# A change to a kernel

A Trainium2 kernel in Tile. Each change is traced through the code before it is run; then its result is given, and at the end why.

## The inputs

From the reference program:

~~~python
kernel_name = 'mk_xattn_ffn_d1_seqx_r4_a1f975'
~~~

The reference program's inputs, by name, type and shape:

~~~text
x: float32 [4, 512, 512]
ctx_1024: float32 [4, 512, 256]
L0_xattn_Wq: float32 [512, 512]
L0_xattn_bq: float32 [512]
L0_xattn_Wk: float32 [256, 512]
L0_xattn_bk: float32 [512]
L0_xattn_Wv: float32 [256, 512]
L0_xattn_bv: float32 [512]
L0_xattn_Wkv_dca: float32 [256, 1024]
L0_xattn_bkv_dca: float32 [1024]
L0_xattn_qn_w: float32 [32]
L0_xattn_qn_b: float32 [32]
L0_xattn_kn_w: float32 [32]
L0_xattn_kn_b: float32 [32]
L0_xattn_kn_dca_w: float32 [32]
L0_xattn_kn_dca_b: float32 [32]
L0_xattn_Wo: float32 [512, 512]
L0_xattn_bo: float32 [512]
L0_ffn_gate_w: float32 [64, 512]
L0_ffn_w_gate: float32 [64, 352, 512]
L0_ffn_w_up: float32 [64, 352, 512]
L0_ffn_w_down: float32 [64, 512, 352]
L0_ffn_sh_gate: float32 [704, 512]
L0_ffn_sh_up: float32 [704, 512]
L0_ffn_sh_down: float32 [512, 704]
~~~

## The kernel

This version passes the check below. Parts that the changes do not touch are left out, as marked.

~~~python
from contextlib import ExitStack
import concourse.bass as bass
import concourse.tile as tile
from concourse import mybir
from concourse.masks import make_identity, make_upper_triangular
from concourse._compat import with_exitstack
F32 = mybir.dt.float32
I32 = mybir.dt.int32
U32 = mybir.dt.uint32
AF = mybir.ActivationFunctionType
ALU = mybir.AluOpType
AX = mybir.AxisListType
P = 128
B, S, D = 4, 512, 512
SC, KD = 512, 256
DCA = 16
SM = SC - DCA
H, HD = 16, 32
NT = B * S // P
TB = S // P
NC = D // P
E, F, TOPK = 64, 352, 6
CAP = 2 * ((B * S * TOPK + E - 1) // E)
CT = CAP // P
NCOL = E * CT
Q = 32
NSLOT = E * CAP
FS = 704
FC = [(0, 128), (128, 128), (256, 96)]
FSC = [(i * P, min(P, FS - i * P)) for i in range((FS + P - 1) // P)]
SCALE = HD ** -0.5
LN_EPS, QK_EPS = 1e-5, 1e-6
WIDTHS = (160, 192, 224, 256, CAP)
HALF = P // 2
BEFORE = 2
FAR = float(1 << 20)
@with_exitstack
def xattn_moe_kernel(ctx, tc, a, out):
    nc = tc.nc
    const = ctx.enter_context(tc.tile_pool(name="const", bufs=1))
    keep = ctx.enter_context(tc.tile_pool(name="keep", bufs=1))
    dram = ctx.enter_context(tc.tile_pool(name="dram", bufs=1, space=bass.MemoryType.DRAM))
    h2_d = dram.tile([B * S, D], F32, name="h2_d")
    h2T_d = dram.tile([D, B * S], F32, name="h2T_d")
    list_d = [dram.tile([NSLOT, 1], I32, name=f"list_d{k}") for k in range(TOPK)]
    eo_d = dram.tile([NSLOT, D], F32, name="eo_d")
    acc = keep.tile([P, NT, D], F32, name="acc")
    ident = const.tile([P, P], F32, name="ident")
    make_identity(nc, ident)
    before = const.tile([P, P], F32, name="before")
    mhalf = const.tile([P, H], F32, name="mhalf")
    nc.gpsimd.memset(mhalf, -0.5)
    less_mean = const.tile([P, P], F32, name="less_mean")
    nc.gpsimd.memset(less_mean, 0.0)
    for r in range(NC):
        nc.gpsimd.memset(less_mean[r * HD:(r + 1) * HD, r * HD:(r + 1) * HD], -1.0 / HD)
    nc.gpsimd.tensor_tensor(less_mean, less_mean, ident, ALU.add)
    ones = const.tile([P, P], F32, name="ones")
    nc.gpsimd.memset(ones, 1.0)
    make_upper_triangular(nc, before, val=1.0, diag=False)
    expert_id = const.tile([P, E], F32, name="expert_id")
    nc.gpsimd.iota(expert_id, pattern=[[1, E]], base=0, channel_multiplier=0,
                   allow_small_or_imprecise_dtypes=True)
    token_id = const.tile([P, NT], I32, name="token_id")
    nc.gpsimd.iota(token_id, pattern=[[P, NT]], base=1, channel_multiplier=1)
    zero_i = const.tile([P, NCOL], I32, name="zero_i")
    nc.gpsimd.memset(zero_i, 0)
    slot_get = keep.tile([P, NT, TOPK], I32, name="slot_get")
    top_w = keep.tile([P, NT, TOPK], F32, name="top_w")
    taken = keep.tile([P, E], F32, name="taken")
    nc.gpsimd.memset(taken, 0.0)
    def layernorm_of(pool, src, tag):
        st = pool.tile([P, 6], F32, tag=tag + "_st", name=tag + "_st")
        nc.vector.bn_stats(st, src)
        mv = pool.tile([P, 2], F32, tag=tag + "_mv", name=tag + "_mv")
        nc.vector.bn_aggr(mv, st)
        ve = pool.tile([P, 1], F32, tag=tag + "_ve", name=tag + "_ve")
        nc.vector.tensor_scalar(ve, mv[:, 1:2], LN_EPS, None, ALU.add)
        r = pool.tile([P, 1], F32, tag=tag + "_r", name=tag + "_r")
        nc.gpsimd.tensor_tensor(r, ve, mhalf[:, :1], ALU.pow)
        return mv[:, 0:1], r
    slabs = ctx.enter_context(tc.tile_pool(name="slabs", bufs=8))
    def slab(*shape):
        n = 1
        for m in shape:
            n *= m
        names = "abc"[:len(shape)]
        return slabs.tile([P, NC * D], F32, tag="slab", name="slab")[:, :n].rearrange(
            f"p ({' '.join(names)}) -> p {' '.join(names)}", **dict(zip(names, shape)))
    sh_gu, sh_down = [], []
    def load_shared():
        for c in range(NC):
            sh_gu.append(slab(2 * FS))
            nc.sync.dma_start(sh_gu[-1], a["sh_guT"][c * P:(c + 1) * P, :])
        for f in range(0, len(FSC), 3):
            sh_down.append(slab(3, D))
            full = min(3, FS // P - f)
            nc.sync.dma_start(sh_down[-1][:, :full, :],
                              a["sh_downT"][f * P:(f + full) * P, :].rearrange("(c p) n -> p c n", p=P))
            if full < 3:
                nc.sync.dma_start(sh_down[-1][:FS % P, full, :], a["sh_downT"][(f + full) * P:, :])
    def shared(b, get):
        xT = slab(NC, S)
        nc.sync.dma_start(xT, h2T_d.rearrange("(c p) n -> p c n", p=P)[:, :, b * S:(b + 1) * S])
        yield
        hid = [get.hid() for _ in range(0, len(FSC), 3)]
        def product(dst, w0):
            for c in range(NC):
                nc.tensor.matmul(dst, sh_gu[c][:, w0:w0 + P], xT[:, c, :], start=c == 0, stop=c == NC - 1)
        for fc, (f0, fn) in enumerate(FSC):
            pg, pu = get.pair()
            product(pg, f0)
            if fn == P:
                product(pu, FS + FS % P + f0)
            else:
                pu = pg[fn:]
            yield
            sg = get.sg()
            nc.scalar.activation(sg[:fn], pg[:fn], AF.Silu)
            nc.vector.tensor_tensor(hid[fc // 3][:fn, fc % 3, :], sg[:fn], pu[:fn], ALU.mult)
            yield
        for m in range(TB):
            pd = get.pd()
            for fc, (f0, fn) in enumerate(FSC):
                nc.tensor.matmul(pd, hid[fc // 3][:fn, fc % 3, m * P:(m + 1) * P], sh_down[fc // 3][:fn, fc % 3, :],
                                 start=fc == 0, stop=fc == len(FSC) - 1)
            t = b * TB + m
            nc.vector.tensor_tensor(acc[:, t, :], pd, acc[:, t, :], ALU.add)
            yield
    swp = ctx.enter_context(tc.tile_pool(name="swp", bufs=1))
    lists = swp.tile([P, 2 * NCOL], I32, name="lists")
    kind_i = swp.tile([P, E], I32, name="kind_i")
    with ExitStack() as att:
        wts = att.enter_context(tc.tile_pool(name="wts", bufs=1))
        w2 = att.enter_context(tc.tile_pool(name="w2", bufs=2))
        small = att.enter_context(tc.tile_pool(name="small", bufs=4))
        ps_s = att.enter_context(tc.tile_pool(name="ps_s", bufs=2, space=bass.MemoryType.PSUM))
        ps_x = att.enter_context(tc.tile_pool(name="ps_x", bufs=2, space=bass.MemoryType.PSUM))
        ps_m = att.enter_context(tc.tile_pool(name="ps_m", bufs=1, space=bass.MemoryType.PSUM))
        ps_c = att.enter_context(tc.tile_pool(name="ps_c", bufs=1, space=bass.MemoryType.PSUM))
# ... lines 141 to 144 left out
        wo = wts.tile([P, NC, D], F32, name="wo")
        gate = wts.tile([P, NC, E], F32, name="gate")
        rows = {n: wts.tile([P, 1, D], F32, name=n) for n in ("bq", "bo")}
        rows.update((n, kv_rows[:, i]) for i, n in enumerate(("bk", "bv", "bkd", "bvd")))
        lnp = wts.tile([P, 6], F32, name="lnp")
        ydT = wts.tile([P, KD // P, B * DCA], F32, name="ydT")
        ys, xs = {}, {}
        def load_y(b, i):
            ys[b, i] = w2.tile([P, KD // P, P], F32, tag="yT", name="yT", bufs=6)
            nc.sync.dma_start(ys[b, i], a["ctxT"][b * SC // P + i])
        def load_x(t):
            xs[t] = w2.tile([P, NC, P], F32, tag="xT", name="xT")
            nc.sync.dma_start(xs[t], a["xT"][t])
        def load_residual(t):
            nc.sync.dma_start(acc[:, t, :], a["x"][t * P:(t + 1) * P, :])
        def load_w(dst, n):
            nc.sync.dma_start(dst, a[n].rearrange("(c p) n -> p c n", p=P))
        def load_row(n):
            nc.sync.dma_start(rows[n][:, 0, :], a[n].partition_broadcast(P))
        wqT = w2.tile([P, NC, SC], F32, tag="pr", name="pr")
        wksT = w2.tile([P, NC, SC], F32, tag="pr", name="pr").rearrange("p a b -> p (a b)").rearrange(
            "p (i c k) -> p i c k", i=2, c=NC)
        biasT = wts.tile([P, 3, NC], F32, name="biasT")
# ... lines 168 to 185 left out
        load_row("bo")
        for k in range(TOPK):
            nc.sync.dma_start(list_d[k].rearrange("(p c) o -> p (c o)", p=P), zero_i)
        load_residual(2)
# ... lines 190 to 192 left out
        def bank():
            return ps_x.tile([P, 512], F32, tag="x", name="x")
        def wide_bank():
            return ps_m.tile([P, 512], F32, tag="mm", name="mm")
        def transposes(src, n, m=P):
            tp = bank().rearrange("p (c n) -> p c n", n=P)
            for c in range(n):
                nc.tensor.transpose(tp[:, c, :m], src[:, c * P:(c + 1) * P], ident[:m, :m])
            return tp[:, :n, :m]
        def head_norm(put, ps, bias, j, rest, m=P, by=None, room=None):
            cen, sq = room or (w2.tile([P, D], F32, tag="hn_cen", name="hn_cen"),
                               w2.tile([P, D], F32, tag="hn_sq", name="hn_sq"))
            if by is None:
                nc.vector.tensor_tensor(cen[:m], ps[:m], bias[:m, 0, :], ALU.add)
            else:
                nc.vector.scalar_tensor_tensor(cen, ps, by, bias[:, 0, :], ALU.mult, ALU.add)
            if room:
                nc.scalar.activation(sq[:m], cen[:m], AF.Square)
            else:
                nc.gpsimd.tensor_tensor(sq[:m], cen[:m], cen[:m], ALU.mult)
            for _ in range(rest[0]):
                yield
            var = small.tile([P, H], F32, tag="hn_var", name="hn_var")
            nc.vector.tensor_reduce(var[:m], sq[:m].rearrange("p (h d) -> p h d", h=H), AX.X, ALU.add)
            nc.vector.tensor_scalar(var[:m], var[:m], 1.0 / HD, QK_EPS, ALU.mult, ALU.add)
            r = small.tile([P, H], F32, tag="hn_r", name="hn_r")
            nc.gpsimd.tensor_tensor(r[:m], var[:m], mhalf[:m], ALU.pow)
            if room:
                yield
            (nc.vector if room else nc.gpsimd).tensor_tensor(
                sq[:m].rearrange("p (h d) -> p h d", h=H), cen[:m].rearrange("p (h d) -> p h d", h=H),
                r[:m].unsqueeze(2).to_broadcast([m, H, HD]), ALU.mult)
# ... lines 225 to 227 left out
        def put_in(dst):
            return lambda tp, w, b: nc.scalar.activation(dst, tp, AF.Identity, bias=b, scale=w)
        def project(ps, lT, w, m=P, part=None):
            n = w.shape[1]
            for c in range(n) if part is None else range(part * n // 2, (part + 1) * n // 2):
                nc.tensor.matmul(ps[:m], lT[:, c, :], w[:, c, :], start=c == 0, stop=c == n - 1)
        vd = wts.tile([B * DCA, D], F32, name="vd")
        kTd = wts.tile([P, B, NC, NC * DCA], F32, name="kTd")
        nc.gpsimd.memset(kTd, 0.0)
        def put_tail_k(tp, w, b):
            for r in range(NC):
                at = slice(r * HD, (r + 1) * HD)
                nc.scalar.activation(kTd[at, :, :, r * DCA:(r + 1) * DCA],
                                     tp[at].rearrange("p g (b k) -> p b g k", b=B), AF.Identity, bias=b[at], scale=w[at])
        def context_tile(b, i, kT, kv):
# ... lines 243 to 250 left out
            project(pv, yT, wv)
            m = min(P, SM - i * P)
            nc.vector.tensor_tensor(kv[:m, i, :], pv[:m], rows["bv"][:m, 0, :], ALU.add)
            if m < P:
# ... lines 255 to 273 left out
        def tail_softmax(t, qT, made_tail):
            b = t // TB
            ps = bank()
            for g in range(NC):
                nc.tensor.matmul(ps[:, g * NC * DCA:(g + 1) * NC * DCA], qT[:, g, :], kTd[:, b, g, :],
                                 start=True, stop=True)
            s = ps[:, :H * DCA].rearrange("p (h k) -> p h k", h=H)
            nd = small.tile([P, H], F32, tag="nd", name="nd")
            nc.vector.tensor_reduce(nd, s, AX.X, ALU.max)
            pd, rd = made_tail[:2]
            nc.vector.tensor_tensor(pd, s, nd.unsqueeze(2).to_broadcast([P, H, DCA]), ALU.subtract)
            nc.scalar.activation(pd, pd, AF.Exp)
            yield
            nc.vector.tensor_reduce(rd, pd, AX.X, ALU.add)
            nc.vector.reciprocal(rd, rd)
        def scores(g, qT, kT):
            pss = []
            for r in range(NC):
                if r % 2 == 0:
                    pss.append(ps_s.tile([P, 2, SC], F32, tag="ps", name="ps"))
                nc.tensor.matmul(pss[-1][:, r % 2, :SM], qT[r * HD:(r + 1) * HD, g, :],
                                 kT[r * HD:(r + 1) * HD, g, :SM], start=True, stop=True)
            nm = small.tile([P, NC], F32, tag="nm", name="nm")
            return pss, nm
        def maximum(pss, nm, i):
            nc.vector.tensor_reduce(nm[:, 2 * i:2 * i + 2], pss[i][:, :, :SM], AX.X, ALU.max, negate=True)
        def exponentials(pr, pss, nm, sm, g, i):
            for r in (2 * i, 2 * i + 1):
                nc.scalar.activation(pr[:, r, :SM], pss[i][:, r % 2, :SM], AF.Exp, bias=nm[:, r:r + 1],
                                     accum_out=sm[:, g * NC + r:g * NC + r + 1])
        def mix_tail(pr, g, pd, rd, sm):
            hs = slice(g * NC, (g + 1) * NC)
            f = small.tile([P, NC], F32, tag="f", name="f")
            nc.vector.tensor_tensor(f, sm[:, hs], rd[:, hs], ALU.mult)
            nc.vector.tensor_tensor(pr[:, :, SM:], pd[:, hs, :], f.unsqueeze(2).to_broadcast([P, NC, DCA]),
                                    ALU.mult)
        def turned(pr, c):
            tp = bank().rearrange("p (h n) -> p h n", n=P)
            for r in range(NC):
                nc.tensor.transpose(tp[:, r, :], pr[:, r, c * P:(c + 1) * P], ident)
            return tp
        def copied(tp, engine):
            pT = w2.tile([P, NC, P], F32, tag="pT", name="pT", bufs=5)
            (engine.copy if engine is nc.scalar else engine.tensor_copy)(pT, tp)
            return pT
        def values(pc, g, c, pT, kv):
            for r in range(NC):
                h = g * NC + r
                nc.tensor.matmul(pc[r * HD:(r + 1) * HD, g, :], kv[:, c, h * HD:(h + 1) * HD], pT[:, r, :],
                                 start=c == 0, stop=c == SC // P - 1)
        def inverse_sums(sm):
            rs = small.tile([P, H], F32, tag="rs", name="rs")
            nc.vector.reciprocal(rs, sm)
            wide = w2.tile([P, H, HD], F32, tag="wide", name="wide", bufs=1)
            nc.gpsimd.tensor_copy(wide, rs.unsqueeze(2).to_broadcast([P, H, HD]))
            return wide
        def finish(t, pc, wide):
            pb = transposes(wide.rearrange("p h d -> p (h d)"), NC)
            rb = w2.tile([P, NC, P], F32, tag="rb", name="rb", bufs=1)
            nc.scalar.copy(rb, pb)
            cT = w2.tile([P, NC, P], F32, tag="cT", name="cT", bufs=1)
# ... lines 335 to 342 left out
            h2 = w2.tile([P, D], F32, tag="h2", name="h2")
# ... lines 344 to 348 left out
            hT = w2.tile([P, NC, P], F32, tag="hT", name="hT", bufs=1)
# ... lines 350 to 355 left out
            nm = small.tile([P, 1], F32, tag="r_nm", name="r_nm")
            nc.vector.tensor_reduce(nm, pl[:, :E], AX.X, ALU.max, negate=True)
            ex = small.tile([P, E], F32, tag="r_ex", name="r_ex")
            se = small.tile([P, 1], F32, tag="r_se", name="r_se")
# ... lines 360 to 362 left out
            top = small.tile([P, 8], F32, tag="r_top", name="r_top")
            nc.vector.max(top, ex)
            ti = small.tile([P, 8], U32, tag="r_ti", name="r_ti")
            nc.vector.max_index(ti, top, ex)
            tf = small.tile([P, 8], F32, tag="r_tf", name="r_tf")
            nc.vector.tensor_copy(tf, ti)
            hot = w2.tile([P, TOPK, E], F32, tag="r_hot", name="r_hot")
            nc.vector.tensor_tensor(hot, expert_id.unsqueeze(1).to_broadcast([P, TOPK, E]),
                                    tf[:, :TOPK].unsqueeze(2).to_broadcast([P, TOPK, E]), ALU.is_equal)
            goes = small.tile([P, E], F32, tag="r_goes", name="r_goes")
# ... lines 373 to 375 left out
            re = small.tile([P, 1], F32, tag="r_re", name="r_re")
            nc.vector.reciprocal(re, se)
            nc.vector.tensor_scalar(top[:, :TOPK], top[:, :TOPK], re, None, ALU.mult)
            ws = small.tile([P, 1], F32, tag="r_ws", name="r_ws")
            nc.vector.tensor_reduce(ws, top[:, :TOPK], AX.X, ALU.add)
            nc.vector.tensor_scalar(ws, ws, 1e-20, None, ALU.add)
            rw = small.tile([P, 1], F32, tag="r_rw", name="r_rw")
# ... lines 383 to 389 left out
            place = small.tile([P, TOPK], F32, tag="r_place", name="r_place")
            nc.vector.tensor_reduce(place, hot, AX.X, ALU.add)
            slot = small.tile([P, TOPK], F32, tag="r_slot", name="r_slot")
            nc.vector.scalar_tensor_tensor(slot, tf[:, :TOPK], float(CAP), place, ALU.mult, ALU.add)
            far = small.tile([P, TOPK], F32, tag="r_far", name="r_far")
            nc.vector.tensor_scalar(far, place, float(CAP), FAR, ALU.is_ge, ALU.mult)
            nc.vector.tensor_tensor(slot, slot, far, ALU.add)
            put = small.tile([P, TOPK], I32, tag="r_put", name="r_put")
            nc.vector.tensor_copy(put, slot)
            nc.vector.tensor_scalar(slot_get[:, t, :], slot, float(NSLOT - 1), None, ALU.min)
            has = small.tile([P, TOPK], F32, tag="r_has", name="r_has")
            nc.vector.tensor_scalar(has, slot, float(NSLOT), rw, ALU.is_lt, ALU.mult)
            nc.vector.tensor_tensor(top_w[:, t, :], top[:, :TOPK], has, ALU.mult)
            for k in range(TOPK):
                if k % 2 == 0:
                    yield
                nc.gpsimd.indirect_dma_start(
                    out=list_d[k][:, :],
                    out_offset=bass.IndirectOffsetOnAxis(ap=put[:, k:k + 1], axis=0),
                    in_=token_id[:, t:t + 1], in_offset=None,
                    bounds_check=NSLOT - 1, oob_is_err=False)
        def plan():
            rounds = [(r0, min(P, NCOL - r0)) for r0 in range(0, NCOL, P)]
            li = [w2.tile([P, TOPK, P], I32, tag="li", name="li") for _ in rounds]
            for l, (r0, rn) in zip(li, rounds):
                for k in range(TOPK):
                    nc.sync.dma_start(l[:rn, k, :], list_d[k].rearrange("(r p) o -> r (p o)", p=P)[r0:r0 + rn, :])
            total = bank()
            nc.tensor.matmul(total[:, :E], ones, taken, start=True, stop=True)
            over = swp.tile([P, len(WIDTHS) - 1, E], F32, name="over")
            for i, w in enumerate(WIDTHS[:-1]):
                nc.vector.tensor_scalar(over[:, i, :], total[:, :E], float(w), None, ALU.is_gt)
            kind_f = swp.tile([P, E], F32, name="kind_f")
# ... lines 423 to 425 left out
            lf = w2.tile([P, NC, P], F32, tag="pT", name="pT", bufs=5)
            for i, (r0, rn) in enumerate(rounds):
                nc.vector.tensor_reduce(lf[:rn, i, :], li[i][:rn].rearrange("p k n -> p n k"), AX.X, ALU.add)
            lx = w2.tile([P, NC, P], F32, tag="pT", name="pT", bufs=5)
            for i, (r0, rn) in enumerate(rounds):
                for h in range(2):
                    nc.vector.tensor_scalar(
# ... lines 433 to 435 left out
            tl = bank()[:, :2 * NCOL].rearrange("p (k r) -> p k r", k=2)
            for i, (r0, rn) in enumerate(rounds):
                for k in range(2):
                    nc.tensor.transpose(tl[:, k, r0:r0 + rn], lx[:rn, 2 * i + k, :], ident[:rn, :rn])
            none = swp.tile([P, 2, NCOL], F32, name="none")
# ... lines 441 to 443 left out
        def new_context():
            return slab(NC, SC), slab(SC // P, D)
        def new_query():
            return w2.tile([P, NC, P], F32, tag="qT", name="qT")
        def run(gens):
            left = []
            for g in gens:
                try:
                    next(g)
                    left.append(g)
                except StopIteration:
                    pass
            return left
        def new_tail():
            return (w2.tile([P, H, DCA], F32, tag="pd", name="pd"),
                    small.tile([P, H], F32, tag="rd", name="rd"), small.tile([P, H], F32, tag="sm", name="sm"))
        kvs, qTs, tail = {0: new_context()}, {}, {}
        def query(t):
            load_x(t)
            qTs[t] = new_query()
            tail[t] = new_tail()
            return query_tile(t, qTs[t], tail[t])
        def context(b, i):
            if i == 0:
                kvs[b] = new_context()
            return context_tile(b, i, *kvs[b])
        per_tile = 2 * NC
        owner = ("finish", "finish", "context", "context", "query", "query", None, None)
        begin = {}
        for t in range(2, NT):
            begin.setdefault((t - 2) * per_tile, []).append(("query", lambda t=t: query(t)))
        for b in range(1, B):
            for i in range(TB):
                begin.setdefault(((b - 1) * TB + i) * per_tile + (1 if i < TB - 1 else -3), []).append(
                    ("context", lambda b=b, i=i: context(b, i)))
        units = [(t, g) for t in range(NT) for g in range(NC)]
        step = [0]
        side = []
        def beside():
            side.extend((n, make()) for n, make in begin.pop(step[0], ()))
            last = owner[step[0] % per_tile]
            for part in sorted(side, key=lambda p: p[0] == last):
                if next(part[1], side) is side:
                    side.remove(part)
            step[0] += 1
        def load_batch(b):
            for i in range(SC // P):
                load_y(b, i)
            for tn in range(b * TB, (b + 1) * TB):
                load_residual(tn)
        engines = {mybir.EngineType.PE, mybir.EngineType.Activation, mybir.EngineType.DVE, mybir.EngineType.Pool}
        with tc.manual_schedule(engines=engines):
            wide = [ps_s.tile([P, 2, SC], F32, tag="ps", name="ps") for _ in range(2)]
            m_bank, c_bank = wide_bank(), ps_c.tile([P, NC, P], F32, tag="pc", name="pc").rearrange("p c n -> p (c n)")
            def centred(dst, wT, k):
                for g in range(NC):
                    nc.tensor.matmul(dst[:, g * P:(g + 1) * P], wT[:, g, k * P:(k + 1) * P], less_mean,
                                     start=True, stop=True)
                return dst
            def bias_row(n, i):
                ps = bank()
                for g in range(NC):
                    nc.tensor.matmul(ps[:, g * P:(g + 1) * P], biasT[:, i, g:g + 1].to_broadcast([P, P]), less_mean,
                                     start=True, stop=True)
                nc.scalar.copy(rows[n][:, 0, :], ps)
            bias_row("bk", 0)
            nc.scalar.copy(wk[:, 0, :], centred(m_bank, wksT[:, 0], 0))
# ... lines 511 to 513 left out
            sums = small.tile([P, NC], F32, tag="ce", name="ce")
            nc.vector.tensor_reduce(sums, wqT, AX.X, ALU.add)
            nc.vector.tensor_scalar(sums, sums, -1.0 / D, None, ALU.mult)
            kT, kv = kvs[0]
            k_banks = [wide[i // 2][:, i % 2, :] for i in range(TB)]
            k_steps = [head_norm(put_in(kT[:, :, i * P:(i + 1) * P]), k_banks[i], rows["bk"], 2, (1, 1),
                                 room=(acc[:, NT - 1 - i, :], acc[:, NT - 1 - TB - i, :])) for i in range(TB)]
            def key_product(i):
                project(k_banks[i], ys[0, i], wk)
            for i in range(2):
                nc.scalar.activation(wqT[:, i, :], wqT[:, i, :], AF.Identity, bias=sums[:, i:i + 1])
            key_product(0)
            next(k_steps[0])
# ... lines 527 to 529 left out
            for i in range(2, NC):
                nc.scalar.activation(wqT[:, i, :], wqT[:, i, :], AF.Identity, bias=sums[:, i:i + 1])
            _, r0 = layernorm_of(small, acc[:, 0, :], "ln1")
            bias_row("bkd", 1)
# ... lines 534 to 546 left out
            def query_start(t, r):
                qTs[t], tail[t] = new_query(), new_tail()
                project(m_bank, xs.pop(t), wq)
                return head_norm(put_in(qTs[t]), m_bank, rows["bq"], 0, (1, 1), by=r,
                                 room=(w2.tile([P, D], F32, tag="hn_cen", name="hn_cen"),
                                       w2.tile([P, D], F32, tag="hn_sq", name="hn_sq")))
# ... lines 553 to 562 left out
            tails = head_norm(put_tail_k, c_bank, rows["bkd"], 4, (1, 1), m,
                              room=(w2.tile([P, D], F32, tag="hn_cen", name="hn_cen"),
                                    w2.tile([P, D], F32, tag="hn_sq", name="hn_sq")))
# ... lines 566 to 573 left out
            pr = w2.tile([P, NC, SC], F32, tag="pr", name="pr")
            def value_product(ps, i):
                project(ps, ys.pop((0, i)), wv)
                rows_i = min(P, SM - i * P)
                nc.vector.tensor_tensor(kv[:rows_i, i, :], ps[:rows_i], rows["bv"][:rows_i, 0, :], ALU.add)
            for i in range(2):
                maximum(*new, i)
# ... lines 581 to 601 left out
            def second_query():
                yield from query1
                yield
                yield
                yield from tail_softmax(1, qTs[1], tail[1])
            side.append(("query", second_query()))
            for u, (t, g) in enumerate(units):
                b, i = divmod(t, TB)
                pd, rd, sm = tail[t]
                if g == 0:
                    pc = ps_c.tile([P, NC, P], F32, tag="pc", name="pc")
                    if i == 2 and b + 2 < B:
                        load_batch(b + 2)
                    if t == NT - 2:
                        load_shared()
                mix_tail(pr, g, pd, rd, sm)
                if g == NC - 1:
                    wide = inverse_sums(sm)
                pr_u = pr
                if u + 1 < len(units):
                    tn, gn = units[u + 1]
                    new = scores(gn, qTs[tn], kvs[tn // TB][0])
                    pr = w2.tile([P, NC, SC], F32, tag="pr", name="pr")
                pT = [copied(turned(pr_u, c), nc.scalar) for c in range(2)]
                if u + 1 < len(units):
                    maximum(*new, 0)
                    maximum(*new, 1)
# ... lines 629 to 631 left out
                pT.append(copied(turned(pr_u, 3), nc.vector))
                if u + 1 < len(units):
                    exponentials(pr, *new, tail[tn][2], gn, 1)
                for c in range(2):
# ... lines 636 to 643 left out
            class Here:
                hid = staticmethod(lambda: w2.tile([P, NC, SC], F32, tag="pr", name="pr")[:, :3, :])
                sg = staticmethod(lambda: w2.tile([P, NC, P], F32, tag="pT", name="pT", bufs=5).rearrange(
                    "p a b -> p (a b)"))
                pair = staticmethod(lambda: (lambda ps: (ps[:, 0, :], ps[:, 1, :]))(
                    ps_s.tile([P, 2, SC], F32, tag="ps", name="ps")))
                pd = staticmethod(lambda: ps_s.tile([P, 2, SC], F32, tag="ps", name="ps")[:, 0, :])
            def advance(steps, n):
                for _ in range(n):
                    next(steps, None)
            (_, oldest), (_, older), (_, newer) = side
            advance(oldest, 1)
            work = shared(0, Here)
            next(work)
            for n_older, n_newer in ((5, 2), (4, 0), (0, 3), (0, 2), (0, 4), (0, 2)):
                next(work)
                advance(older, n_older)
                advance(newer, n_newer)
                next(work)
            advance(newer, 4)
            lists_made = plan()
            for _ in range(TB):
                next(lists_made, None)
                next(work)
            for steps in (oldest, older, newer, lists_made, work):
                assert next(steps, None) is None
    ewp = ctx.enter_context(tc.tile_pool(name="ewp", bufs=2))
    m2 = ctx.enter_context(tc.tile_pool(name="m2", bufs=2))
    cgp = ctx.enter_context(tc.tile_pool(name="cgp", bufs=6))
    psum = ctx.enter_context(tc.tile_pool(name="psum", bufs=1, space=bass.MemoryType.PSUM))
    pa, ph, pg, pu, pl, pt, pd0, pd1 = (psum.tile([P, 512], F32, name=n)
                                        for n in ("pa", "ph", "pg", "pu", "pl", "pt", "pd0", "pd1"))
    class There:
        pairs, pds = [(pg, pu), (pa, pl)], [pd0, ph, pd1, pt]
        hid = staticmethod(lambda: m2.tile([P, CT, D], F32, tag="eo", name="eo"))
        sg = staticmethod(lambda: m2.tile([P, 512], F32, tag="sg", name="sg"))
        @classmethod
        def pair(cls):
            cls.pairs.append(cls.pairs.pop(0))
            return cls.pairs[-1]
        @classmethod
        def pd(cls):
            cls.pds.append(cls.pds.pop(0))
            return cls.pds[-1]
    def up_weights(e):
        wgu = ewp.tile([P, NC, 2 * F], F32, tag="wgu", name="wgu")
        nc.sync.dma_start(wgu, a["w_gu"][e])
        return wgu
    def down_weights(e):
        wd = ewp.tile([P, len(FC), D], F32, tag="wd", name="wd")
        nf = F // P
        nc.sync.dma_start(wd[:, :nf, :], a["w_down"][e, :nf * P, :].rearrange("(c p) n -> p c n", p=P))
        nc.sync.dma_start(wd[:F - nf * P, nf, :], a["w_down"][e, nf * P:, :])
        return wd
    def tokens(e):
        xg = m2.tile([P, 2 * CT, D // 2], F32, tag="xg", name="xg")
        if e < 2:
            nc.gpsimd.memset(xg, 0.0)
        for k in range(2 * CT):
            at = e * 2 * CT + k
            nc.gpsimd.indirect_dma_start(
                out=xg[:, k, :], out_offset=None, in_=h2_d.rearrange("t (h n) -> (t h) n", h=2),
                in_offset=bass.IndirectOffsetOnAxis(ap=lists[:, at:at + 1], axis=0),
                bounds_check=2 * B * S - 1, oob_is_err=False)
        return xg
    def turned_tokens(xg):
        xT = m2.tile([P, NC, CAP], F32, tag="xT", name="xT")
        half = P // 2
        for a in range(2):
            for s in range(2):
                nc.vector.transpose(
                    xT[s * half:(s + 1) * half].rearrange("p c (k a i) -> p k c a i", a=2, i=Q)[:, :, :, a, :],
                    xg[a * half:(a + 1) * half, :, s * P:(s + 1) * P].rearrange("p k (c d) -> p k c d", d=Q))
        return xT
    PE = mybir.EngineType.PE
    def by_width(kind, work, lo=0, hi=len(WIDTHS)):
        if hi - lo == 1:
            work(WIDTHS[lo])
            return
        mid = (lo + hi) // 2
        with tc.If(kind < mid) as cmp:
            by_width(kind, work, lo, mid)
        with cmp.Else():
            by_width(kind, work, mid, hi)
    f2, n2 = FC[-1]
    UP = F + n2 - HALF
    def gate_up_product(dst, w0, wgu, xT, lo, hi):
        for c in range(NC):
            nc.tensor.matmul(dst, wgu[:, c, w0:w0 + P], xT[:, c, lo:hi], start=c == 0, stop=c == NC - 1)
    TWO = (CT - 1) * P
    def gate_up_first(hid, wgu, xT, kind):
        def both(n):
            m = min(n, TWO)
            gate_up_product(pa[:, :m], 0, wgu, xT, 0, m)
            gate_up_product(pa[:, TWO:TWO + m], UP, wgu, xT, 0, m)
            for c in range(NC // 2):
                for i in range(2):
                    nc.tensor.matmul(ph[i * HALF:(i + 1) * HALF, :n], wgu[:, i * NC // 2 + c, UP + f2:UP + f2 + HALF],
                                     xT[:, i * NC // 2 + c, :n], start=c == 0, stop=c == NC // 2 - 1)
        by_width(kind, both)
        sg = m2.tile([P, 512], F32, tag="sg", name="sg")
        nc.scalar.activation(sg[:, :TWO], pa[:, :TWO], AF.Silu)
        nc.vector.tensor_tensor(hid[:, 0, :TWO], sg[:, :TWO], pa[:, TWO:], ALU.mult)
        uh = m2.tile([HALF, CAP], F32, tag="uh", name="uh", bufs=1)
        nc.scalar.copy(uh, ph[HALF:, :CAP])
        nc.vector.tensor_tensor(uh, uh, ph[:HALF, :CAP], ALU.add)
        return uh
    def gate_up_second(hid, wgu, xT, uh, kind):
        f0 = FC[1][0]
        m = CAP - TWO
        def both(n):
            if n > TWO:
                gate_up_product(pg[:, :m], 0, wgu, xT, TWO, CAP)
                gate_up_product(pu[:, :m], UP, wgu, xT, TWO, CAP)
            gate_up_product(pg[:, m:m + n], f0, wgu, xT, 0, n)
            gate_up_product(pu[:, m:m + n], UP + f0, wgu, xT, 0, n)
            gate_up_product(pl[:, :n], f2, wgu, xT, 0, n)
        by_width(kind, both)
        sg = m2.tile([P, 512], F32, tag="sg", name="sg")
        nc.scalar.activation(sg, pg, AF.Silu)
        nc.vector.tensor_tensor(hid.rearrange("p c n -> p (c n)")[:, TWO:TWO + 512], sg, pu, ALU.mult)
        sg = m2.tile([P, 512], F32, tag="sg", name="sg")
        nc.scalar.activation(sg[:n2, :CAP], pl[:n2, :CAP], AF.Silu)
        nc.vector.tensor_tensor(hid[HALF:n2, 2, :CAP], sg[HALF:n2, :CAP], pl[n2:, :CAP], ALU.mult)
        nc.vector.tensor_tensor(hid[:HALF, 2, :CAP], sg[:HALF, :CAP], uh, ALU.mult)
    def down(e, hid, wd, kind):
        eo = m2.tile([P, CT, D], F32, tag="eo", name="eo")
        rows = eo_d[e * CAP:(e + 1) * CAP, :]
        def part(pd, m, fc):
            fn = FC[fc][1]
            nc.tensor.matmul(pd, hid[:fn, fc, m * P:(m + 1) * P], wd[:fn, fc, :],
                             start=fc == 0, stop=fc == len(FC) - 1)
        def half(pd, i):
            for fc, (f0, fn) in enumerate(FC):
                for d in range(2):
                    nc.tensor.matmul(pd[d * HALF:(d + 1) * HALF, i * D // 2:(i + 1) * D // 2],
                                     hid[:fn, fc, P + i * HALF:P + (i + 1) * HALF],
                                     wd[:fn, fc, d * D // 2:(d + 1) * D // 2],
                                     start=fc == 0, stop=fc == len(FC) - 1)
        def little(dst, rows):
            nc.tensor.matmul(dst[:, :32], rows, wd[:, 0, :32], start=True, stop=True)
        half(pd1, 0)
        part(pd0, 0, 0)
        yield
        part(pd0, 0, 1)
        yield
        with tc.If(kind >= sum(w <= P + HALF for w in WIDTHS)) as over:
            half(pd1, 1)
            with tc.If(kind >= sum(w <= TWO for w in WIDTHS)) as over_two:
                for fc in range(len(FC)):
                    part(pt, 2, fc)
            with over_two.Else():
                little(pt, hid[:, 0, P:2 * P])
        with over.Else():
            little(pd1[:HALF, D // 2:], hid[:, 0, P:P + HALF])
        nc.scalar.copy(eo[:, 2, :], pt)
        nc.scalar.copy(eo[:, 1, :], pd1)
        for d in range(2):
            nc.sync.dma_start(rows[P:2 * P, d * D // 2:(d + 1) * D // 2].rearrange("(i p) n -> p i n", p=HALF),
                              eo[d * HALF:(d + 1) * HALF, 1, :].rearrange("p (i n) -> p i n", i=2))
        part(pd0, 0, 2)
        nc.scalar.copy(eo[:, 0, :], pd0)
        nc.sync.dma_start(rows.rearrange("(m p) n -> p m n", p=P)[:, ::2, :], eo[:, ::2, :])
        yield
    others = {b: shared(b, There) for b in range(1, B)}
    next(others[1])
    held = up_weights(0)
    wd = down_weights(0)
    for b in range(1, BEFORE):
        for _ in others[b]:
            pass
    for b in range(BEFORE, B):
        next(others[b])
    kinds = [nc.values_load(kind_i[0:1, e:e + 1], engines=[PE], min_val=0, max_val=len(WIDTHS) - 1,
                            skip_runtime_bounds_check_because="a sum of len(WIDTHS) - 1 comparisons")
             for e in range(E)]
    xg = {e: tokens(e) for e in range(2)}
    xT = turned_tokens(xg.pop(0))
    rest = iter(())
    up = {e: up_weights(e) for e in range(1, 2)}
    with tc.manual_schedule(engines=engines | {mybir.EngineType.SP}):
        for e in range(E):
            wgu, xT_e = held, xT
            hid = m2.tile([P, len(FC), CAP], F32, tag="ehid", name="ehid")
            uh = gate_up_first(hid, wgu, xT_e, kinds[e])
            if e + 2 < E:
                xg[e + 2] = tokens(e + 2)
            if e + 1 < E:
                xT = turned_tokens(xg.pop(e + 1))
            next(rest, None)
            gate_up_second(hid, wgu, xT_e, uh, kinds[e])
            next(rest, None)
            held = up.pop(e + 1, None)
            if e + 2 < E:
                up[e + 2] = up_weights(e + 2)
            next(rest, None)
            rest = down(e, hid, wd, kinds[e])
            if e + 1 < E:
                wd = down_weights(e + 1)
        for _ in rest:
            pass
        left = {t: TOPK + (t >= BEFORE * TB) for t in range(NT)}
        def added(t):
            left[t] -= 1
            if not left[t]:
                nc.sync.dma_start(out[t * P:(t + 1) * P, :], acc[:, t, :])
        spare = [m2.tile([P, 2 * CT, D // 2], F32, tag="xg", name="xg") for _ in range(2)]
        places = [None] * 6 + [x[:, 2 * c:2 * c + 2, :].rearrange("p k n -> p (k n)") for x in spare for c in range(CT)]
        gathered = []
        def gather(t, k):
            g = places[len(gathered) % len(places)]
            if g is None:
                g = cgp.tile([P, D], F32, tag="g", name="g")
            nc.gpsimd.indirect_dma_start(
                out=g[:, :], out_offset=None, in_=eo_d[:, :],
                in_offset=bass.IndirectOffsetOnAxis(ap=slot_get[:, t, k:k + 1], axis=0))
            gathered.append((t, k, g))
        def combine(rows):
            ready = iter(rows)
            for i in range(len(rows)):
                while len(gathered) < min(i + len(places), len(rows)):
                    gather(*next(ready))
                t, k, g = gathered[i]
                nc.vector.scalar_tensor_tensor(acc[:, t, :], g, top_w[:, t, k:k + 1], acc[:, t, :],
                                               ALU.mult, ALU.add)
                added(t)
                yield
        late = range(BEFORE, B)
        whole = [t for b in range(BEFORE) for t in range(b * TB, (b + 1) * TB)]
        tiles = []
        for i, b in enumerate(late):
            tiles += whole[i * len(whole) // len(late):(i + 1) * len(whole) // len(late)] + list(
                range(b * TB, (b + 1) * TB))
        sums = combine([(t, k) for t in tiles for k in range(TOPK)])
        slices = len(FSC) + TB
        behind = len(places) - 2
        done = 0
        for i, b in enumerate(late):
            for n, _ in enumerate(others[b]):
                if n < 2 * len(FSC):
                    if n % 2 == 0:
                        continue
                    step = i * slices + n // 2 + 1
                else:
                    m = n - 2 * len(FSC)
                    added(b * TB + m)
                    step = i * slices + len(FSC) + m + 1
                last = step == len(late) * slices
                while done < NT * TOPK * step // (len(late) * slices) - (behind // 2 if last else behind):
                    next(sums)
                    done += 1
        for _ in sums:
            pass
def kernel(**inputs):
    import numpy as np
    import concourse.bacc as bacc
    from concourse.bass_utils import run_bass_kernel_spmd
    i = {n: np.asarray(v) for n, v in inputs.items()}
    x_, f_ = "L0_xattn_", "L0_ffn_"
    def k_v(w):
        w = w.reshape(w.shape[:-1] + (H, 2, HD))
        return [w[..., j, :].reshape(w.shape[:-3] + (D,)) for j in range(2)]
    def experts(w):
        return w.reshape(E, F, 2, 2, NC, Q).transpose(0, 3, 2, 5, 4, 1).reshape(E, P, NC, F)
    host = {
        "x": i["x"].reshape(B * S, D),
        "xT": i["x"].reshape(NT, P, NC, P).transpose(0, 3, 2, 1),
        "ctxT": i["ctx_1024"].reshape(B * SC // P, P, KD // P, P).transpose(0, 3, 2, 1),
        "ctx_lastT": i["ctx_1024"][:, SM:].reshape(B * DCA, KD // P, P).transpose(2, 1, 0),
        "wo": i[x_ + "Wo"], "bo": i[x_ + "bo"],
        "gate_wT": i[f_ + "gate_w"].T,
        "w_down": i[f_ + "w_down"].transpose(0, 2, 1),
        "sh_gateT": i[f_ + "sh_gate"].T, "sh_upT": i[f_ + "sh_up"].T, "sh_downT": i[f_ + "sh_down"].T,
    }
    gate, up = experts(i[f_ + "w_gate"]), experts(i[f_ + "w_up"])
    f = FC[-1][0]
    host["w_gu"] = np.concatenate([gate, up[..., f + HALF:], up[..., :f + HALF]], axis=3)
    host["sh_guT"] = np.concatenate([host.pop("sh_gateT"), np.roll(host.pop("sh_upT"), FS % P, axis=1)], axis=1)
    wk, host["wv"] = k_v(np.concatenate([i[x_ + "Wk"], i[x_ + "Wv"]], axis=1))
    bk, host["bv"] = k_v(np.concatenate([i[x_ + "bk"], i[x_ + "bv"]]))
    wkd, host["wvd"] = np.split(i[x_ + "Wkv_dca"], 2, axis=1)
    bkd, host["bvd"] = np.split(i[x_ + "bkv_dca"], 2)
    for n, w in (("wkT", wk), ("wkdT", wkd), ("wqT", i[x_ + "Wq"])):
        host[n] = w.T.reshape(NC, P, -1).transpose(1, 0, 2)
    host["biasT"] = np.stack([bk, bkd, i[x_ + "bq"]]).reshape(3, NC, P).transpose(2, 0, 1)
    host["lnp"] = np.stack([np.tile(i[x_ + n], P // HD) for n in
                            ("qn_w", "qn_b", "kn_w", "kn_b", "kn_dca_w", "kn_dca_b")], axis=1)
    nc = bacc.Bacc("TRN2", target_bir_lowering=False, num_devices=1)
    arrays, aps = {}, {}
    for n, v in host.items():
        v = np.ascontiguousarray(v)
        arrays[f"in_{n}"] = v
        aps[n] = nc.dram_tensor(f"in_{n}", v.shape, mybir.dt.from_np(v.dtype), kind="ExternalInput").ap()
    out = nc.dram_tensor("out", (B * S, D), F32, kind="ExternalOutput").ap()
    with tile.TileContext(nc) as tc:
        xattn_moe_kernel(tc, aps, out)
    r = run_bass_kernel_spmd(nc, [arrays], core_ids=[0])
    return r.results[0]["out"].reshape(B, S, D)
~~~

## The check

Each version is built for the chip and then run in the instruction-level simulator with its race detector on. The run must end, and the outputs must be finite and agree with the reference within bounds. A version can fail by a data race, a semaphore race, a deadlock, NaN or inf, wrong values, a read of memory that it has not written, or a refusal by the build. The simulator fills memory that was never written with NaN and refuses most reads of bytes that still belong to an earlier tile. Tile gives a tile its slot at its first write; tiles of one tag take their slots in the order in which the code first writes them, while other ready work may be reordered; a deadlock over slots is found when the kernel is built.

## Change 1, to the kernel above

~~~diff
--- before.py
+++ after.py
@@ -32,7 +32,6 @@
 LN_EPS, QK_EPS = 1e-5, 1e-6
 WIDTHS = (160, 192, 224, 256, CAP)
 HALF = P // 2
-BEFORE = 2
 FAR = float(1 << 20)
 @with_exitstack
 def xattn_moe_kernel(ctx, tc, a, out):
@@ -669,10 +668,17 @@
                 assert next(steps, None) is None
     ewp = ctx.enter_context(tc.tile_pool(name="ewp", bufs=2))
     m2 = ctx.enter_context(tc.tile_pool(name="m2", bufs=2))
-    cgp = ctx.enter_context(tc.tile_pool(name="cgp", bufs=6))
+    latep = ctx.enter_context(tc.tile_pool(name="latep", bufs=2))
     psum = ctx.enter_context(tc.tile_pool(name="psum", bufs=1, space=bass.MemoryType.PSUM))
     pa, ph, pg, pu, pl, pt, pd0, pd1 = (psum.tile([P, 512], F32, name=n)
                                         for n in ("pa", "ph", "pg", "pu", "pl", "pt", "pd0", "pd1"))
+    for ps in (ph, pt, pd1):
+        nc.vector.memset(ps, 0.0)
+    class Late:
+        hid = staticmethod(lambda: latep.tile([P, 3, S], F32, tag="hid", name="hid"))
+        sg = staticmethod(lambda: There.sg())
+        pair = staticmethod(lambda: There.pair())
+        pd = staticmethod(lambda: There.pd())
     class There:
         pairs, pds = [(pg, pu), (pa, pl)], [pd0, ph, pd1, pt]
         hid = staticmethod(lambda: m2.tile([P, CT, D], F32, tag="eo", name="eo"))
@@ -805,14 +811,13 @@
         nc.scalar.copy(eo[:, 0, :], pd0)
         nc.sync.dma_start(rows.rearrange("(m p) n -> p m n", p=P)[:, ::2, :], eo[:, ::2, :])
         yield
-    others = {b: shared(b, There) for b in range(1, B)}
+    others = {b: shared(b, There if b > 1 else Late) for b in range(1, B)}
     next(others[1])
     held = up_weights(0)
     wd = down_weights(0)
-    for b in range(1, BEFORE):
-        for _ in others[b]:
-            pass
-    for b in range(BEFORE, B):
+    for _ in range(2 * len(FSC)):
+        next(others[1])
+    for b in range(2, B):
         next(others[b])
     kinds = [nc.values_load(kind_i[0:1, e:e + 1], engines=[PE], min_val=0, max_val=len(WIDTHS) - 1,
                             skip_runtime_bounds_check_because="a sum of len(WIDTHS) - 1 comparisons")
@@ -842,20 +847,21 @@
                 wd = down_weights(e + 1)
         for _ in rest:
             pass
-        left = {t: TOPK + (t >= BEFORE * TB) for t in range(NT)}
+        left = {t: TOPK + (t >= TB) for t in range(NT)}
         def added(t):
             left[t] -= 1
             if not left[t]:
                 nc.sync.dma_start(out[t * P:(t + 1) * P, :], acc[:, t, :])
-        spare = [m2.tile([P, 2 * CT, D // 2], F32, tag="xg", name="xg") for _ in range(2)]
-        places = [None] * 6 + [x[:, 2 * c:2 * c + 2, :].rearrange("p k n -> p (k n)") for x in spare for c in range(CT)]
+        places = []
+        for _ in range(2):
+            x = m2.tile([P, 2 * CT, D // 2], F32, tag="xg", name="xg").rearrange("p k n -> p (k n)")
+            w = ewp.tile([P, NC, 2 * F], F32, tag="wgu", name="wgu").rearrange("p c f -> p (c f)")
+            places += [y[:, i * D:(i + 1) * D] for y, n in ((x, CT), (w, NC * 2 * F // D)) for i in range(n)]
         gathered = []
         def gather(t, k):
             g = places[len(gathered) % len(places)]
-            if g is None:
-                g = cgp.tile([P, D], F32, tag="g", name="g")
             nc.gpsimd.indirect_dma_start(
-                out=g[:, :], out_offset=None, in_=eo_d[:, :],
+                out=g, out_offset=None, in_=eo_d[:, :],
                 in_offset=bass.IndirectOffsetOnAxis(ap=slot_get[:, t, k:k + 1], axis=0))
             gathered.append((t, k, g))
         def combine(rows):
@@ -868,32 +874,28 @@
                                                ALU.mult, ALU.add)
                 added(t)
                 yield
-        late = range(BEFORE, B)
-        whole = [t for b in range(BEFORE) for t in range(b * TB, (b + 1) * TB)]
-        tiles = []
-        for i, b in enumerate(late):
-            tiles += whole[i * len(whole) // len(late):(i + 1) * len(whole) // len(late)] + list(
-                range(b * TB, (b + 1) * TB))
-        sums = combine([(t, k) for t in tiles for k in range(TOPK)])
-        slices = len(FSC) + TB
+        def slices():
+            for m in range(TB):
+                next(others[1])
+                added(TB + m)
+                yield
+            for b in range(2, B):
+                for n, _ in enumerate(others[b]):
+                    if n >= 2 * len(FSC):
+                        added(b * TB + n - 2 * len(FSC))
+                    elif n % 2 == 0:
+                        continue
+                    yield
+        def tiles_of(b):
+            return list(range(b * TB, (b + 1) * TB))
+        sums = combine([(t, k) for b in (0, 2, 1, 3) for t in tiles_of(b) for k in range(TOPK)])
+        last = TB + 2 * (len(FSC) + TB) - 1
         behind = len(places) - 2
         done = 0
-        for i, b in enumerate(late):
-            for n, _ in enumerate(others[b]):
-                if n < 2 * len(FSC):
-                    if n % 2 == 0:
-                        continue
-                    step = i * slices + n // 2 + 1
-                else:
-                    m = n - 2 * len(FSC)
-                    added(b * TB + m)
-                    step = i * slices + len(FSC) + m + 1
-                last = step == len(late) * slices
-                while done < NT * TOPK * step // (len(late) * slices) - (behind // 2 if last else behind):
-                    next(sums)
-                    done += 1
-        for _ in sums:
-            pass
+        for step, _ in enumerate(slices(), 1):
+            while done < min(NT * TOPK, NT * TOPK * step // last - (behind if step < last else 0)):
+                next(sums)
+                done += 1
 def kernel(**inputs):
     import numpy as np
     import concourse.bacc as bacc
~~~

### Trace

1. The hunks, in order.
- Hunk 1 removes `BEFORE`.
- Hunk 2 replaces `cgp` (tag `g`, 6 slots of 2048 bytes) by `latep` (tag `hid`, 2 slots of `[P, 3, S]`), adds VectorE memsets of banks `ph`, `pt`, `pd1`, and adds class `Late`.
- Hunk 3 gives batch 1 `Late` and stops its generator before the down products.
- Hunk 4 changes `left`, and builds `places` from two `xg` tiles and two `wgu` tiles.
- Hunk 5 adds `slices()`, the tile order (0, 2, 1, 3), and new pacing from `last`, `behind`, `done`. The closing `for _ in sums` is removed.

2. Constants. `CAP = 2 * 192 = 384`, `CT = 3`, `NT = 16`, `TB = 4`, `len(FSC) = 6`, `TOPK = 6`. No use of `BEFORE` or `cgp` remains in the printed lines.

3. Space. `cgp` held 6 × 2048 = 12288 bytes per partition. `latep` holds 2 × 3 × 512 × 4 = 12288 bytes. The total is unchanged. The spare tiles reuse tags `xg` and `wgu` at their existing shapes.

4. The memsets. They are fp32 VectorE writes to PSUM, which the Trainium skill page "PSUM — Partial Sum Buffer" allows for 4-byte dtypes. They are three consecutive instructions with no inputs, on different banks. What removed writers do they replace? Batch 1's down products used to fill `pd0, ph, pd1, pt` whole before the expert loop. The loop reads more than a narrow expert writes:
- `nc.scalar.copy(uh, ph[HALF:, :CAP])` reads 384 columns, and a width of 160 writes 160.
- `nc.scalar.copy(eo[:, 2, :], pt)` reads the whole bank, and `little` writes 32 columns or the branch is skipped.
- `nc.scalar.copy(eo[:, 1, :], pd1)` reads the whole bank, and `half(pd1, 0)` writes 256 columns.

All three are now zero-filled under their own names. `pd0` is written whole by `part(pd0, 0, 0)` with `start` set before its copy. Every group on these banks still opens with `start`, so the written-bits after a memset do not matter.

5. Do `pa`, `pl`, `pg`, `pu` still get a full write? After its first yield, `shared` yields twice per `fc`, so `2 * len(FSC)` = 12 calls cover all six chunks, the last product into `hid` included. `There.pair` alternates: fc 0 takes `(pg, pu)` and fc 1 takes `(pa, pl)`, each written over 128 partitions × 512 columns. All four banks are defined before expert 0. `Late` reaches `There` through lambdas, which resolve after both classes exist.

6. Slots of `hid`. Batch 1 asks for `range(0, 6, 3)` = 2 tiles, and `latep` has `bufs=2`. Both stay live until `slices()` reads them, and nothing else allocates that tag. Had they been `eo` tiles they would have blocked `down`, and `Late.hid` avoids that. Batches 2 and 3 create their `eo` tiles only when resumed in `slices()`, after expert 63's stores, and batch 3's pair follows batch 2's last down product in TensorE order. For chunk 5, `fn` = 64 rows are written and `[:fn]` are read.

7. Slots of `slab`, 8 in all. `sh_gu` holds 4 and `sh_down` holds 2. Batch 1's `xT` is last read in fc 5, before the expert loop, and batch 0's earlier still. The loads for batches 2 and 3 take the two remaining slots once those reads end: 4 + 2 + 2 = 8.

8. `places`. Each `x` is 6 × 256 = 1536 fp32 and gives 3 places. Each `w` is 4 × 704 = 2816 fp32 and gives `2816 // 512` = 5 places, ending at column 2560. The list has 16 entries, so `behind` = 14. Gathers 0–2 first write spare `xg` 0, gathers 3–7 `wgu` 0, gathers 8–10 `xg` 1, and gathers 11–15 `wgu` 1. Their slots are freed by `turned_tokens` and `gate_up_second` of experts 62 and 63, none of which depends on a gather. Reuse: at row i, gathers run up to index i + 15, whose place last held row i − 1, and that row's sum is already traced. Each sum reads the 512 columns its gather wrote, SBUF to SBUF. No cycle forms.

9. The count of `slices()`. Batch 1 gives 4 steps. Each later generator yields n = 0..15: odd n below 12 give 6 steps and n = 12..15 give 4. The total is 4 + 10 + 10 = 24, while `last` = 4 + 20 − 1 = 23. The difference means that the sums finish one step early.
- Step 1: 96 // 23 − 14 < 0, so no sum is issued.
- Step 4: 16 − 14 = 2.
- Step 14: 58 − 14 = 44.
- Step 22: 91 − 14 = 77.
- Step 23: 96 − 0 = 96.
- Step 24: min(96, 100) = 96, so nothing is issued.

`combine` yields 96 times, after `added(t)`, so exactly 96 calls complete every row with no `StopIteration`. The removed drain loop is not needed.

10. Is any tile stored before its last addition? `left` is 6 for tiles 0–3, whose shared part came from `shared(0, Here)`, and 7 for tiles 4–15.
- Batch 1: `next(others[1])` traces `tensor_tensor(acc[:, t, :], pd, acc[:, t, :], ALU.add)` and then `added(4 + m)` follows, at steps 1–4. Its rows 48–71 come later and trigger the stores.
- Batch 2: the shared additions come at steps 11–14, and rows 24–47 end at step 15 (62 − 14 = 48).
- Batch 3: tiles 12–15 get their shared addition at steps 21–24. Tile 15 reaches `left` = 1 at step 23 and is stored at step 24.

Each `added` call is traced after its addition, so the seventh call always stores a complete tile. Batch 1's generator is left at its last yield with all its work traced.

11. Banks in the tail. `There.pds` is unrotated when the tail starts, so batch 1 takes `pd0, ph, pd1, pt`, and each down group writes a whole bank from `start=fc == 0`. Tile orders these writes after the last expert's copies out of the same tiles. TensorE runs batch 1's down products and then batch 2's gate products, and VectorE runs in trace order. Every wait points to an earlier traced instruction.

12. Values. The zeros in `ph`, `pt` and `pd1` reach only slots beyond an expert's width. A gathered row lies inside the width, or it is row `NSLOT - 1` with weight 0 from `has`, and a finite value times 0 adds nothing. The order of additions into `acc` changes, which affects rounding only. The left-out parts of `context_tile`, `finish`, `head_norm`, `plan` and `query_tile` are not touched by the diff.

13. Weighing. No fault was found in space, slots, counts or ordering. The riskiest new accesses are the whole-bank reads of `ph`, `pt` and `pd1` by expert 0, which lost their earlier writers, and `nc.vector.memset(ps, 0.0)` over those three banks closes them. Next is the pacing with `last` = 23 against 24 steps, closed by `min(NT * TOPK, ...)`. The version should build, run to the end and agree with the reference.

Verdict before the run: it passes the check (chance of passing: 85 in 100).

### Result

The version passed the check.

## Why change 1 passed

A near version read memory that it had not written, or went out of bounds:

~~~text
RuntimeError: Attempt to read data for psum tensor ph_7159 (id: 591) accessed memory that's potentially conflicting with
  - ps_6992 (line 648, id: 581)
~~~

From that version to this one:

~~~diff
--- before.py
+++ after.py
@@ -673,4 +673,6 @@
     pa, ph, pg, pu, pl, pt, pd0, pd1 = (psum.tile([P, 512], F32, name=n)
                                         for n in ("pa", "ph", "pg", "pu", "pl", "pt", "pd0", "pd1"))
+    for ps in (ph, pt, pd1):
+        nc.vector.memset(ps, 0.0)
     class Late:
         hid = staticmethod(lambda: latep.tile([P, 3, S], F32, tag="hid", name="hid"))
~~~

The weakest place was the first expert's reads of PSUM columns that a narrow expert does not write. In `gate_up_first` the matmuls write `ph[i * HALF:(i + 1) * HALF, :n]`, with `n` as low as 160. `nc.scalar.copy(uh, ph[HALF:, :CAP])` then reads 384 columns.

In the original kernel, batch 1's four down products filled `pd0, ph, pd1, pt` whole before the expert loop. The change moves them into `slices()`, after the loop. `nc.vector.memset(ps, 0.0)` over `ph`, `pt`, `pd1` is now the first full write.

The deciding rule is the simulator's, seen in the message: most reads of bytes that still belong to an earlier tile are refused. Without the memsets, the read of `ph_7159` met bytes of `ps_6992`, an attention-phase tile named `ps`. The message does not name the instruction. It is likely the copy into `uh`, the first traced read of `ph`.

The copies of `pt` and `pd1` into `eo` have the same gap by the code; removing only those two memsets was not run. The Trainium skill page "PSUM — Partial Sum Buffer" says VectorE writes leave the written-bits alone. That is harmless here, because each group opens with `start`. The pass settles nothing about the chip.

The trace in hindsight. Step 4 decided it: it named the down products that no longer precede the expert loop, and the partial writes to `ph`, `pt` and `pd1` that the memsets cover.

Step 13 has one slip: it calls the read of `ph` whole-bank, but `ph[HALF:, :CAP]` covers 384 of the bank's 512 columns, as step 4 counted. 

The counts hold on recomputation: 12288 bytes both ways, 16 places, 24 steps against `last` = 23, and paces 2, 44, 48, 77, 96.

Step 12's claim that a gathered row lies inside the width rests on left-out lines of `plan` and `finish`, which likely set `kind_i` and `taken`. Step 6's remark that `eo` tiles would have blocked `down` was not run. The pass settles the slots of `hid` and `slab`, at the build, and the removed drain loop, in the simulator.

To carry over. When a change moves or delays matmuls that filled PSUM tiles whole, list each later read of those tiles and compare its columns with what the narrowest branch writes. Check that some write under the tile's own name covers the rest before the first read.
